# A change to a kernel

A Trainium2 kernel in raw Bass. Each change is traced through the code before it is run; then its result is given, and at the end why.

## The inputs

The reference program's inputs, by name, type and shape:

~~~text
L0_attn_states: float32 [4, 1024, 128]
L0_attn_Wq: float32 [128, 1024]
L0_attn_bq: float32 [1024]
L0_attn_Wk: float32 [128, 1024]
L0_attn_bk: float32 [1024]
L0_attn_Wv: float32 [128, 1024]
L0_attn_bv: float32 [1024]
L0_attn_Wo: float32 [1024, 128]
L0_attn_bo: float32 [128]
L0_ffn_q_w: float32 [128, 128]
L0_ffn_q_b: float32 [128]
L0_ffn_k_w: float32 [128, 64]
L0_ffn_k_b: float32 [64]
L0_ffn_v_w: float32 [128, 64]
L0_ffn_v_b: float32 [64]
L0_ffn_o_w: float32 [128, 128]
L0_ffn_o_b: float32 [128]
L0_ffn_router_w: float32 [128, 8]
L0_ffn_router_b: float32 [8]
L0_ffn_w1: float32 [8, 128, 256]
L0_ffn_b1: float32 [8, 256]
L0_ffn_w2: float32 [8, 256, 128]
L0_ffn_b2: float32 [8, 128]
~~~

## The kernel

This version passes the check below. Parts that the changes do not touch are left out, as marked.

~~~python
from contextlib import ExitStack
import concourse.bass as bass
from concourse import mybir
F32 = mybir.dt.float32
F16 = mybir.dt.float16
BF16 = mybir.dt.bfloat16
U32 = mybir.dt.uint32
ALU = mybir.AluOpType
ACT = mybir.ActivationFunctionType
AX = mybir.AxisListType
P = 128
B, S, D = 4, 1024, 128
T = S // P
NT = B * T
HALF = 512
H1, DH = 16, 64
PAIRS = H1 // 2
N1 = B * PAIRS
WSCALE = 64.0
H2, KD = 16, 4
LAT = H2 * KD
GH = 4
GROUPS = H2 // GH
# ... lines 24 to 27 left out
E, F = 8, 256
FC = F // P
EPS = 1e-5
# ... lines 31 to 40 left out
class Steps:
    def __init__(self, eng, sem, per=0, turn=0):
        self.eng, self.sem, self.n, self.turn = eng, sem, 0, turn
        self.base = turn * per
    def done(self, ins):
        self.n += 1
        ins.then_inc(self.sem, 1)
        return self.n
    def now(self, n=None):
        self.eng.wait_ge(self.sem, self.count(n))
    def count(self, n=None):
        return self.base + (self.n if n is None else n)
def upto(eng, sem, count):
    if not isinstance(count, int) or count > 0:
        eng.wait_ge(sem, count)
def build(nc, states, Wq, bq, Wk, bk, Wv, bv, Wo, bo, q_w, q_b, k_w, k_b, v_w, v_b, o_w, o_b,
          router_w, router_b, w1, b1, w2, b2, out):
    x_dram = states.rearrange("b (t p) d -> p (b t) d", p=P)
    out_dram = out.rearrange("b (t p) d -> p (b t) d", p=P)
# ... lines 60 to 62 left out
    with ExitStack() as ctx:
        def sb(name, shape, dt=F32):
            return ctx.enter_context(nc.sbuf_tensor(name, shape, dt))
        def sem(name):
            return ctx.enter_context(nc.semaphore(name))
        apart = sem("apart")
        def wait_apart(eng, semaphore, count):
            if not isinstance(count, int) or count > 0:
                eng.wait_ge(semaphore, count)
                eng.sem_inc(apart, 1)
        psum = ctx.enter_context(nc.psum_tensor("psum", [P, 8 * HALF], F32))
        def bank(n, count=1):
            return psum[:, n * HALF:(n + count) * HALF]
        X = sb("X", [P, NT, D])
        acc = sb("acc", [P, NT, D])
        hs = sb("hs", [P, NT, D])
        ident = sb("ident", [P, P])
        identb = sb("identb", [P, P], BF16)
        stats = sb("stats", [P, NT, 6])
        mv = sb("mv", [P, NT, 2])
        rstd = sb("rstd", [P, NT])
        mhalf = sb("mhalf", [P, NT])
        bo_b = sb("bo_b", [P, D])
        vb_b = sb("vb_b", [P, LAT])
        ob_b = sb("ob_b", [P, D])
        rb_b = sb("rb_b", [P, E])
        w_lat = sb("w_lat", [P, 2 * LAT])
        w_lat_in = sb("w_lat_in", [P, 2 * LAT])
# ... lines 91 to 108 stand in the diff
        W_all = a1.take(PAIRS * NSLOT * P // 2, F16).rearrange("p (n j c) -> p n j c", n=PAIRS, j=NSLOT)
        qk_bias = a1.take(2 * PAIRS).rearrange("p (t n) -> p t n", t=2)
        pick_bias = a1.take(P // 2, F16)
        ones = a1.take(DH)
        a0 = Arena(a1.at)
        w_in = a0.take(3 * H1 * DH).rearrange("p (t n) -> p t n", t=3)
        w_hi = a0.take(H1 * DH // 2, F16)
        bias_in = a0.take(2 * P).rearrange("p (t n) -> p t n", t=2)
        vbias = a0.take(H1 * DH)
        vb_hi = a0.take(H1 * DH // 2, F16)
# ... lines 119 to 125 stand in the diff
        def norm_stats(dve, steps, src, b):
            for t in range(T):
                steps.done(nc.vector.bn_stats(stats[:, b * T + t, :], src(t)))
            steps.now()
            for t in range(b * T, (b + 1) * T):
                last = nc.vector.bn_aggr(mv[:, t, :], stats[:, t, :])
            return last
        with nc.Block() as block:
            @block.sync
            def _(sp):
                for b in range(B):
# ... lines 137 to 143 stand in the diff
                    for at, src, step in ((0, q_b, HD), (LAT, k_b, KD)):
                        sp.dma_start(b_lat[at + d * H2:at + (d + 1) * H2, :],
                                     src.rearrange("(h r) -> h r", r=step)[:, d:d + 1], allow_slow_non_contiguous=True).then_inc(small_in, 16)
            @block.scalar
            def _(act):
# ... lines 149 to 155 left out
                for dst, src in ((bo_b, bo), (vb_b, v_b), (ob_b, o_b), (rb_b, router_b)):
                    act.dma_start(dst[:, :], src.partition_broadcast(P)).then_inc(small_in, 16)
                act.wait_ge(w_got, 48)
                for t, slot in enumerate((QSLOT, KSLOT, VSLOT)):
                    nc.scalar.activation(W_all[:, :, slot, :], w_in[:, t, :].rearrange("p (n c) -> p n c", n=PAIRS),
                                         ACT.Copy, scale=WSCALE).then_inc(whi_done, 1)
                act.wait_ge(b_got, 64)
                nc.scalar.activation(vb_hi[0:64, :], vbias[0:64, :], ACT.Copy, scale=WSCALE).then_inc(whi_done, 1)
                for b in range(B):
                    act.wait_ge(xt_ps, b + 1)
                    nc.scalar.copy(xT_all[:, b, 0, :], bank(2 * b, 2)).then_inc(xt_hi, 1)
                act.wait_ge(biasT_ps, 1)
                act.wait_ge(xt_lo, 1)
                nc.scalar.copy(qk_bias, bank(0)[:, 0:2 * PAIRS].rearrange("p (t n) -> p t n", t=2)).then_inc(a0s, 1)
                nc.scalar.copy(b1T[:, :], bank(0)[:, 2 * PAIRS:2 * PAIRS + E * FC]).then_inc(a0s, 1)
                act.wait_ge(small_in, 16 * SMALL)
                for t in range(2):
                    half = slice(t * LAT, (t + 1) * LAT)
                    nc.scalar.copy(w_lat[:, half].rearrange("p (d h) -> p d h", d=KD),
                                   w_lat_in[:, half].rearrange("p (h d) -> p d h", d=KD)).then_inc(a0s, 1)
                nc.scalar.copy(acc[:, :, :], bo_b[:, :].unsqueeze(1).to_broadcast([P, NT, D])).then_inc(a0s, 1)
                act.wait_ge(a0s, 5)
            @block.gpsimd
            def _(pool):
                nc.gpsimd.memset(ident[:, :], 0.0).then_inc(consts0, 1)
                pool.wait_ge(consts0, 1)
                nc.gpsimd.affine_select(out=ident[:, :], in_=ident[:, :], compare_op=ALU.not_equal, fill=1.0,
                                        base=0, pattern=[[-1, P]], channel_multiplier=1).then_inc(consts, 1)
                nc.gpsimd.memset(vbias, 0.0).then_inc(consts, 1)
                nc.gpsimd.memset(bias_in, 0.0).then_inc(consts, 1)
                nc.gpsimd.memset(mhalf[:, :], -0.5).then_inc(consts, 1)
                nc.gpsimd.memset(ones, 1.0).then_inc(consts, 1)
                pool.wait_ge(consts, 1)
                nc.gpsimd.tensor_copy(identb[:, :], ident[:, :]).then_inc(consts, 1)
                pool.wait_ge(consts, 6)
                for b in range(B):
                    now = slice(b * T, (b + 1) * T)
                    pool.wait_ge(mv0, b + 1)
                    nc.gpsimd.tensor_scalar(rstd[:, now], mv[:, now, 1], EPS, None, ALU.add).then_inc(p0, 1)
                    pool.wait_ge(p0, b + 1)
                    nc.gpsimd.tensor_tensor(rstd[:, now], rstd[:, now], mhalf[:, now], ALU.pow).then_inc(rstd0, 1)
            @block.vector
            def _(dve):
# ... lines 199 to 205 left out
                for b in range(B):
                    dve.wait_ge(x_in[b], 16)
                    norm_stats(dve, steps, lambda t: X[:, b * T + t, :], b).then_inc(mv0, 1)
# ... lines 209 to 218 left out
                nc.vector.scalar_tensor_tensor(
                    W_all[32:64, :, VSLOT + 2, :], vbias[32:64, :].rearrange("p (n c) -> p n c", n=PAIRS), WSCALE,
                    rows[32:64], ALU.mult, ALU.subtract).then_inc(wlo_done, 1)
# ... lines 222 to 227 left out
                for b in range(B):
                    dve.wait_ge(xt_hi, b + 1)
                    nc.vector.tensor_tensor(xT_all[:, b, 1, :], bank(2 * b, 2), xT_all[:, b, 0, :],
                                            ALU.subtract).then_inc(xt_lo, 1)
            @block.tensor
            def _(pe):
                pe.wait_ge(consts, 1)
                for b in range(B):
                    pe.wait_ge(xn0, b + 1)
                    for t in range(T):
                        last = nc.tensor.transpose(bank(2 * b, 2)[:, t * P:(t + 1) * P], hs[:, b * T + t, :], ident[:, :])
                    last.then_inc(xt_ps, 1)
                pe.wait_ge(b_got, 64)
                pe.wait_ge(xt_lo, 1)
                for t in range(2):
                    last = nc.tensor.transpose(bank(0)[:, t * PAIRS:(t + 1) * PAIRS], bias_in[0:PAIRS, t, :],
                                               ident[0:PAIRS, 0:PAIRS])
                pe.wait_ge(small_in, 16 * SMALL)
# ... lines 246 to 252 stand in the diff
        xT = a1b.take(S, F16).rearrange("p (h s) -> p h s", h=2)
        probs = [[a1b.take(w) for w in WIDTH] for _ in range(2)]
        q_hi = [[a1b.take(S // 2, F16) for _ in range(2)] for _ in range(2)]
        q_lo = [[a1b.take(S // 2, F16) for _ in range(2)] for _ in range(2)]
# ... lines 257 to 291 left out
        with nc.Block() as block:
            @block.sync
            def _(sp):
                def load_inputs(n):
                    if not isinstance(n, int) or n > 0:
                        sp.wait_ge(qk_done, 2 * n)
                    at = bass.ds(n % PAIRS, 1)
# ... lines 299 to 329 left out
            def _(pe):
                def project(n, j):
# ... lines 332 to 336 left out
                    for half in range(2):
                        passes = ((0, 0), (0, 1), (1, 0))
# ... lines 339 to 342 left out
                def values(n):
                    pe.wait_ge(wv_in, 16 * (n + 1))
                    pe.wait_ge(xt_in, 16 * (n + 1))
                    for t in range(T):
                        if t in (0, T // 2):
                            upto(pe, den_read, 2 * n - 3 + 2 * t // T)
                        tok = slice(t * P, (t + 1) * P)
# ... lines 350 to 355 left out
                def scores(s, g, par):
                    for kt, q0, n, c in CAUSAL[g]:
                        k = k_hl[par][s][:, kt * P:(kt + 1) * P]
                        nc.tensor.matmul(SC[s][:, c:c + n], k, q_hi[par][s][:, q0:q0 + n], start=True, stop=False,
                                         skip_group_check=True)
# ... lines 361 to 380 left out
                def output(n):
                    pe.wait_ge(ctx_ready, n + 1)
                    pe.wait_ge(wo_in, 16 * (n + 1))
                    for t in range(T):
                        last = nc.tensor.matmul(PJ[:, t * P:(t + 1) * P], ctxT[:, t * P:(t + 1) * P], w_o,
                                                start=True, stop=True)
                    last.then_inc(wo_done, 1)
# ... lines 388 to 489 left out
            def _(pool):
# ... lines 491 to 493 left out
                def mask(i, s, g):
                    wait_apart(pool, exp_done, 10 * i + 2 * g + s + 1)
                    tiles = probs[s][g].rearrange("p (a c) -> p a c", a=2)[:, :, 0:P]
# ... lines 497 to 512 left out
            def _(dve):
# ... lines 514 to 526 left out
                def normalise(n, steps):
                    for half in range(2):
                        dve.wait_ge(den_done, 2 * n + half + 1)
                        now = slice(half * HALF, (half + 1) * HALF)
# ... lines 531 to 541 left out
                def pair(i, par, first=False, last=False):
# ... lines 543 to 552 left out
                    for s in range(2):
                        steps.now(n0 + 1 + s)
                        v = sum_lo[s][:, 3 * P:]
                        nc.vector.tensor_tensor(v, v, probs[s][0][:, 7 * P:], ALU.add).then_inc(lo_summed, 1)
# ... lines 557 to 578 left out
                    for s in range(2):
                        v = sum_hi[s][:, 2 * P:]
                        steps.now(n0 + 9 + s)
                        ins = nc.vector.tensor_tensor(v, v, probs[s][4][:, 2 * P:], ALU.add)
# ... lines 583 to 587 left out
                low_part(0, 0, 0)
                low_part(0, 1, 0)
                each_pair(dve, pair)
                steps = Steps(dve, d1, D1, N1)
# ... lines 592 to 597 stand in the diff
        k_rows = [a2.take(GH * S // 2, BF16).rearrange("p (j t) -> p j t", j=GH) for _ in range(2)]
        kpm_rows = [a2.take(GH * S // 2, BF16).rearrange("p (j t) -> p j t", j=GH) for _ in range(2)]
        v_cols = [a2.take(T * GH * 32).rearrange("p (t j c) -> p t j c", t=T, j=GH) for _ in range(2)]
        ow_rows = [a2.take(D) for _ in range(2)]
# ... lines 602 to 624 left out
        def wide(row, count=T):
            return row.unsqueeze(1).to_broadcast([P, count, row.shape[-1]])
        def batch(v, b):
            return v[:, b * T:(b + 1) * T, :]
        with nc.Block() as block:
            @block.vector
            def _(dve):
                steps = Steps(dve, d2)
                def moments(src, b, turn):
                    at = 2 * b + turn
                    slot = (at % B) * T
# ... lines 636 to 643 left out
                def normed(dst, src, b, turn):
                    slot = ((2 * b + turn) % B) * T
                    dve.wait_ge(rstd2, 2 * b + turn + 1)
                    for t in range(T):
                        last = nc.vector.tensor_scalar(dst[:, t, :], src[:, t, :], mv[:, slot + t, 0:1],
                                                       rstd[:, slot + t:slot + t + 1], ALU.subtract, ALU.mult)
                    return last
# ... lines 651 to 686 left out
            def _(pool):
                def inverse_deviation(b, turn):
                    at = 2 * b + turn
                    now = slice((at % B) * T, (at % B + 1) * T)
# ... lines 691 to 733 left out
            def _(act):
# ... lines 735 to 749 left out
                def queries_keys(b):
# ... lines 751 to 760 left out
                    nc.scalar.activation(qk[m], bank(4, 2), ACT.Identity, bias=b_lat[:, 0:1]).then_inc(qk_ready, 1)
                    nc.scalar.activation(qk_part[m][0], bank(4, 2), ACT.Identity, bias=b_lat[:, 0:1]
                                         ).then_inc(part_ready[0], 1)
                def parts(b):
                    m = b % 2
                    act.wait_ge(kpm_ready, b + 1)
                    nc.scalar.copy(kpm_part[m][0], kpm).then_inc(kpm_part_ready[0], 1)
                    act.wait_ge(rest_ready, b + 1)
                    nc.scalar.copy(qk_part[m][1], qk_rest).then_inc(part_ready[1], 1)
                    act.wait_ge(kpm_rest_ready, b + 1)
                    nc.scalar.copy(kpm_part[m][1], kpm_rest).then_inc(kpm_part_ready[1], 1)
# ... lines 772 to 775 left out
            def _(pe):
                for b in range(B):
# ... lines 778 to 790 left out
                        pe.wait_ge(lv_ready, b - 1)
                    for t in range(T):
                        last = nc.tensor.matmul(bank(6 + m)[:, t * LAT:(t + 1) * LAT], hsT[m][:, t * P:(t + 1) * P], w_lv[:, :],
                                                start=True, stop=True, skip_group_check=True)
# ... lines 795 to 800 stand in the diff
                    m = b % 2
                    for c in range(PARTS):
                        sp.wait_ge(part_ready[c], b + 1)
                        sp.dma_start(q_dram[b, c, :, :], qk_part[m][c][0:LAT, :]).then_inc(parts_out[m], 16)
                        sp.dma_start(k_dram[b, c, :, :, :].rearrange("c r t -> r c t"), thrice(qk_part[m][c][LAT:, :])
                                     ).then_inc(parts_out[m], 16)
                        sp.wait_ge(kpm_part_ready[c], b + 1)
                        sp.dma_start(kpm_dram[b, c, :, :, :].rearrange("c r t -> r c t"), thrice(kpm_part[m][c][LAT:, :])
                                     ).then_inc(parts_out[m], 16)
                for m in range(2):
                    sp.wait_ge(parts_out[m], 16 * BATCH_DMAS * B // 2)
# ... lines 812 to 832 left out
        q_clear, v_ready, t_done, e_done, lpv_done = (sem("q_clear"), sem("v_ready"), sem("t_done"), sem("e_done"),
                                                      sem("lpv_done"))
# ... lines 835 to 843 left out
        def unit(n, u):
            m = AHEAD + 2 * u
            return n + m // UNITS, m % UNITS
        def batch_tiles(v, n, first, count):
            if isinstance(n, int):
                at = (n // GROUPS) * T + first
                return v[:, at:at + count, :]
            return v[:, bass.ds((n // GROUPS) * T + first, count), :]
        with nc.Block() as block:
            @block.sync
            def _(sp):
# ... lines 855 to 862 left out
                def load_ow(n, par):
                    at = (n % GROUPS) * GH * KD
                    for j in range(GH):
                        row = at + j * KD
                        src = o_w[row:row + KD, :] if isinstance(n, int) else o_w[bass.ds(row, KD), :]
                        sp.dma_start(ow_rows[par][32 * j:32 * j + KD, :], src).then_inc(ow_in[par], 16)
# ... lines 869 to 886 left out
            def _(pool):
                def take_values(n, par):
                    at = (n % GROUPS) * GH * KD
# ... lines 890 to 893 left out
                def turn(n, par):
                    pool.wait_ge(v_ready, n)
                    wait_apart(pool, t_done, 64 * (n - 1))
                    nc.gpsimd.memset(q_rows[par][MAXROW:MAXROW + PARTS * GH, :, :].rearrange("p j t -> p (j t)").bitcast(F32),
                                     0.0).then_inc(q_clear, 1)
                    pool.wait_ge(q_clear, n - 1)
                    pool.wait_ge(lpv_done, STEPS3 * (n - 1))
# ... lines 901 to 906 stand in the diff
            @block.tensor
            def _(pe):
                def scores(n, par, u, j):
                    half, kt, at = u // T, u % T, GH * u + j
# ... lines 911 to 914 left out
                def values(n, par, u):
                    half, kt = u // T, u % T
# ... lines 917 to 1049 left out
            def _(dve):
# ... lines 1051 to 1104 left out
                def add(n, h):
                    dve.wait_ge(proj3_done, 2 * n + h + 1)
                    upto(dve, proj3_added, 2 * n + h)
                    v = batch_tiles(acc, n, 4 * h, 4)
                    nc.vector.tensor_tensor(v, PO.rearrange("p (t c) -> p t c", t=4), v, ALU.add).then_inc(proj3_added, 1)
# ... lines 1110 to 1176 left out
                group(N2 - 1, 1, last=True)
                read_outputs(N2 - 1, 1)
                end = Steps(dve, d3s, 3, 1)
                invert(N2 - 1, 1, end)
# ... lines 1181 to 1259 stand in the diff
                step(nc.vector.tensor_reduce(row_sum, logits, AX.X, ALU.add))
                step(nc.vector.reciprocal(row_rcp, row_sum))
                step(nc.vector.tensor_tensor(logits, logits, over_e(row_rcp), ALU.mult))
                for t in range(NT):
# ... lines 1264 to 1269 left out
                step(nc.vector.scalar_tensor_tensor(row_sum, sorted8[:, :, 0], 1e-8, sorted8[:, :, 1], ALU.add, ALU.add))
                step(nc.vector.reciprocal(row_rcp, row_sum))
                for k, dst in ((0, c_tok), (1, picked)):
                    step(nc.vector.tensor_tensor(dst, wide(iota_e[:, :], NT), over_e(index_f[:, :, k]), ALU.is_equal))
# ... lines 1274 to 1442 stand in the diff
        "L0_ffn_w2", "L0_ffn_b2"]
def kernel(**inputs):
    import numpy as np
    from concourse import bacc
# ... lines 1447 to 1457 left out
~~~

## The check

Each version is built for the chip and then run in the instruction-level simulator with its race detector on. The run must end, and the outputs must be finite and agree with the reference within bounds. A version can fail by a data race, a semaphore race, a deadlock, NaN or inf, wrong values, a read of memory that it has not written, or a refusal by the build. The simulator fills memory that was never written with NaN and refuses most reads of bytes that still belong to an earlier tile. The race detector takes semaphore waits and drains, with what follows from them, as order. Queue order serves between TensorE's matmuls and transposes, except in the row-tile case below; on another engine it does not order a compute instruction's write after an earlier compute instruction's read, whatever the distance. It also counts as data races, when nothing orders them, two engines on one PSUM bank and 32-partition quadrant, reads included; two matmuls from different row tiles of one tiling mode into one bank and quadrant; and two Pool instructions in which different Q7 cores both read or both write the same 16 partitions, the cores being counted from each operand's start partition. A wait on an engine's compute instruction covers its earlier compute instructions. Most reads of SBUF or PSUM bytes last written under another tensor's name are refused, padding included.

## Change 1, to the kernel above

~~~diff
--- before.py
+++ after.py
@@ -91,18 +91,18 @@
         b_lat = sb("b_lat", [P, 1])
         w_lv = sb("w_lv", [P, LAT])
         w_router = sb("w_router", [P, E])
-        b2_sb = sb("b2_sb", [P, D])
         b1_in = sb("b1_in", [P, P])
         b1T = sb("b1T", [P, E * FC])
         iota_e = sb("iota_e", [P, E])
-        arena = sb("arena", [P, 37300])
+        ARENA, TOP = 37300, 2 * E * F
+        arena = sb("arena", [P, ARENA])
         class Arena:
-            def __init__(self, at=0):
-                self.at = at
+            def __init__(self, at=0, end=ARENA - TOP):
+                self.at, self.end = at, end
             def take(self, words, dt=F32):
                 v = arena[:, self.at:self.at + words]
                 self.at += words
-                assert self.at <= 37300, self.at
+                assert self.at <= self.end, self.at
                 return v if dt == F32 else v.bitcast(dt)
         a1 = Arena()
         xT_all = a1.take(B * S, F16).rearrange("p (b h s) -> p b h s", b=B, h=2)
@@ -119,7 +119,7 @@
         x_in = [sem(f"x_in{b}") for b in range(B)]
         small_in, w_got, b_got = sem("small_in"), sem("w_got"), sem("b_got")
         consts0, consts = sem("consts0"), sem("consts")
-        SMALL = 4 + 6 + 2 * KD
+        SMALL = 4 + 5 + 2 * KD
         d0, p0, a0s = sem("d0"), sem("p0"), sem("a0s")
         rstd0, xn0, xt_ps, xt_hi, xt_lo = sem("rstd0"), sem("xn0"), sem("xt_ps"), sem("xt_hi"), sem("xt_lo")
         biasT_ps, whi_done, wlo_done, mv0 = sem("biasT_ps"), sem("whi_done"), sem("wlo_done"), sem("mv0")
@@ -137,7 +137,7 @@
                     sp.dma_start(X[:, b * T:(b + 1) * T, :], x_dram[:, b * T:(b + 1) * T, :]).then_inc(x_in[b], 16)
                 HD = D // H2
                 for dst, src in ((w_lat_in[:, 0:LAT], q_w.rearrange("d (h r) -> d h r", r=HD)[:, :, 0:KD]),
-                                 (w_lat_in[:, LAT:], k_w), (w_lv[:, :], v_w), (w_router[:, :], router_w), (b2_sb[0:E, :], b2),
+                                 (w_lat_in[:, LAT:], k_w), (w_lv[:, :], v_w), (w_router[:, :], router_w),
                                  (b1_in[0:E * FC, :], b1.rearrange("e (c f) -> (e c) f", c=FC))):
                     sp.dma_start(dst, src).then_inc(small_in, 16)
                 for d in range(KD):
@@ -246,7 +246,7 @@
                 last = nc.tensor.transpose(bank(0)[:, 2 * PAIRS:2 * PAIRS + E * FC], b1_in[0:E * FC, :],
                                            ident[0:E * FC, 0:E * FC])
                 last.then_inc(biasT_ps, 1)
-        a1b = Arena(a1.at)
+        a1b = Arena(a1.at, ARENA)
         w_qk = a1b.take(4 * P // 2, F16).rearrange("p (j c) -> p j c", j=4)
         w_v = a1b.take(3 * P // 2, F16).rearrange("p (j c) -> p j c", j=3)
         w_o = a1b.take(D)
@@ -592,6 +592,10 @@
                 steps.base -= 2
                 normalise(N1 - 1, steps)
                 add_output(N1 - 1)
+        top = Arena(ARENA - TOP, ARENA)
+        w1_in = top.take(E * F).rearrange("p (e f) -> p e f", e=E)
+        w1_parts = top.take(E * F, F16).rearrange("p (e h f) -> p e h f", e=E, h=2)
+        w1_got, w1_split = sem("w1_got"), sem("w1_split")
         a2 = Arena()
         lat_vals = a2.take(NT * LAT).rearrange("p (t c) -> p t c", t=NT)
         q_rows = [a2.take(GH * S // 2, BF16).rearrange("p (j t) -> p j t", j=GH) for _ in range(2)]
@@ -795,6 +799,7 @@
                     last.then_inc(lv_ps, 1)
             @block.sync
             def _(sp):
+                sp.dma_start(w1_in, w1.rearrange("e d f -> d e f")).then_inc(w1_got, 16)
                 def thrice(v):
                     return v.unsqueeze(1).to_broadcast([LAT, PARTS, S])
                 for b in range(B):
@@ -901,6 +906,12 @@
                     take_values(n, par)
                 for n in range(2):
                     take_values(n, n)
+                pool.wait_ge(w1_got, 16)
+                nc.gpsimd.tensor_scalar(w1_in, w1_in, WSCALE, None, ALU.mult).then_inc(w1_split, 1)
+                pool.wait_ge(w1_split, 1)
+                nc.gpsimd.tensor_copy(w1_parts[:, :, 0, :], w1_in).then_inc(w1_split, 1)
+                pool.wait_ge(w1_split, 2)
+                nc.gpsimd.tensor_tensor(w1_parts[:, :, 1, :], w1_in, w1_parts[:, :, 0, :], ALU.subtract).then_inc(w1_split, 1)
                 with pool.Fori(1, N2 // 2) as k:
                     for par in range(2):
                         turn(2 * k + par, par)
@@ -1181,79 +1192,242 @@
                 normalise(N2 - 1, 1, end)
                 turn_outputs(end)
                 add(N2 - 1, 1)
-        def tiles(v, b, count=T, first=0):
-            return v[:, bass.ds(b * T + first, count), :]
         a4 = Arena()
         mT = a4.take(B * S, F16).rearrange("p (h t) -> p h t", h=2)
-        w1_parts = a4.take(E * F, F16).rearrange("p (e h f) -> p e h f", e=E, h=2)
+        mT_b = [a4.take(S) for _ in range(2)]
         cw = a4.take(E * NT).rearrange("p (e t) -> p e t", e=E)
         c_tok = a4.take(NT * E).rearrange("p (t e) -> p t e", t=NT)
-        a4k = a4.at
-        w1_in = a4.take(E * F).rearrange("p (e f) -> p e f", e=E)
-        m_b = a4.take(S).rearrange("p (t d) -> p t d", t=T)
-        mT_b = a4.take(S)
         logits = a4.take(NT * E).rearrange("p (t e) -> p t e", t=NT)
         sorted8 = a4.take(NT * E).rearrange("p (t e) -> p t e", t=NT)
         index8 = a4.take(NT * E, U32).rearrange("p (t e) -> p t e", t=NT)
         index_f = a4.take(NT * 2).rearrange("p (t k) -> p t k", t=NT)
         picked = a4.take(NT * E).rearrange("p (t e) -> p t e", t=NT)
         row_top, row_sum, row_rcp = (a4.take(NT) for _ in range(3))
-        w1_got, hi4, lo4, m_ready, mT_ps, mT_ready, lg_ps, lg_ready = (
-            sem("w1_got"), sem("hi4"), sem("lo4"), sem("m_ready"), sem("mT_ps"), sem("mT_ready"), sem("lg_ps"),
-            sem("lg_ready"))
-        mhi_ready, mlo_ready, w1hi, exp4, cen4, d4 = (sem("mhi_ready"), sem("mlo_ready"), sem("w1hi"), sem("exp4"),
-                                                      sem("cen4"), sem("d4"))
+        shift = a4.take(NT)
+        w1_e = [a4.take(F, F16).rearrange("p (h f) -> p h f", h=2) for _ in range(2)]
+        w2_e = [a4.take(FC * D).rearrange("p (c d) -> p c d", c=FC) for _ in range(2)]
+        act_e = [[a4.take(S) for _ in range(FC)] for _ in range(2)]
+        c_rows = a4.take(S)
+        b2_pad = a4.take(D)
+        HP = [bank(0, 2), bank(2, 2)]
+        YP = [bank(4, 2), bank(6, 2)]
+        mT_ps, mT_ready, mhi_ready, mlo_ready = sem("mT_ps"), sem("mT_ready"), sem("mhi_ready"), sem("mlo_ready")
+        lg_ps, lg_ready, exp4, cen4, d4, cw_ready = (sem("lg_ps"), sem("lg_ready"), sem("exp4"), sem("cen4"), sem("d4"),
+                                                     sem("cw_ready"))
+        w1_ready = [sem(f"w1_ready{m}") for m in range(2)]
+        w2_ready = [sem(f"w2_ready{m}") for m in range(2)]
+        h_done, gelu_done, y_done, y_added = sem("h_done"), sem("gelu_done"), sem("y_done"), sem("y_added")
+        cT_ps, cT_ready, b2_done, b2_added, pad4 = sem("cT_ps"), sem("cT_ready"), sem("b2_done"), sem("b2_added"), sem("pad4")
+        stats5, pow5, rstd5, normed5, out_ready, d5 = (sem("stats5"), sem("pow5"), sem("rstd5"), sem("normed5"),
+                                                       sem("out_ready"), sem("d5"))
+        dve_normed5, b2_in, stored = sem("dve_normed5"), sem("b2_in"), sem("stored")
+        N4 = E * B
+        BIASES_AT = 2 * B - 1
+        HT = T // 2
         def over_e(col):
             return col.unsqueeze(2).to_broadcast([P, NT, E])
         with nc.Block() as block:
             @block.sync
             def _(sp):
-                sp.dma_start(w1_in, w1.rearrange("e d f -> d e f")).then_inc(w1_got, 16)
-                sp.wait_ge(w1_got, 16)
+                def load(e, par):
+                    sp.dma_start(w1_e[par], w1_parts[:, bass.ds(e, 1), :, :].rearrange("p a h f -> p (a h) f")
+                                 ).then_inc(w1_ready[par], 16)
+                    src = w2[bass.ds(e, 1), :, :].rearrange("a (c p) d -> p (a c) d", p=P)
+                    sp.dma_start(w2_e[par], src).then_inc(w2_ready[par], 16)
+                for e in range(2):
+                    load(e, e)
+                sp.wait_ge(pad4, 2)
+                sp.dma_start(b2_pad[0:E, :], b2).then_inc(b2_in, 16)
+                with sp.Fori(1, E // 2) as k:
+                    for par in range(2):
+                        sp.wait_ge(y_done, B * (2 * k + par - 1))
+                        load(2 * k + par, par)
+                for b in range(B):
+                    now = slice(b * T, (b + 1) * T)
+                    sp.wait_ge(out_ready, b + 1)
+                    sp.dma_start(out_dram[:, now, :], X[:, now, :]).then_inc(stored, 16)
+                sp.wait_ge(stored, 16 * B)
             @block.tensor
             def _(pe):
-                with pe.Fori(0, B) as b:
-                    pe.wait_ge(m_ready, b + 1)
+                def turn_inputs(b):
+                    if b >= 2:
+                        pe.wait_ge(lg_ready, b - 1)
                     for t in range(T):
-                        last = nc.tensor.transpose(bank(0, 2)[:, t * P:(t + 1) * P], m_b[:, t, :], ident[:, :])
+                        last = nc.tensor.transpose(YP[b % 2][:, t * P:(t + 1) * P], acc[:, b * T + t, :], ident[:, :])
                     last.then_inc(mT_ps, 1)
-                    pe.wait_ge(mT_ready, b + 1)
+                def route(b):
+                    pe.wait_ge(mhi_ready, b + 1)
                     for t in range(T):
-                        last = nc.tensor.matmul(bank(2)[:, t * E:(t + 1) * E], mT_b[:, t * P:(t + 1) * P], w_router[:, :],
-                                                start=True, stop=True, skip_group_check=True)
+                        last = nc.tensor.matmul(YP[b % 2][:, t * E:(t + 1) * E], mT_b[b % 2][:, t * P:(t + 1) * P],
+                                                w_router[:, :], start=True, stop=True, skip_group_check=True)
                     last.then_inc(lg_ps, 1)
-                    pe.wait_ge(mhi_ready, b + 1)
-                    pe.wait_ge(lg_ready, b + 1)
+                def hidden(e, par, b, first):
+                    n = B * e + b
+                    if b == 0:
+                        pe.wait_ge(w1_ready[par], 16 * (e // 2 + 1))
+                    if isinstance(e, int) and e == 0:
+                        pe.wait_ge(mlo_ready, b + 1)
+                    for c in range(FC):
+                        if not first:
+                            pe.wait_ge(gelu_done, FC * (n - 1) + c + 1)
+                        for half in range(2):
+                            tok = slice(b * S + half * HALF, b * S + (half + 1) * HALF)
+                            passes = ((0, 0), (0, 1), (1, 0))
+                            for m, (w, x) in enumerate(passes):
+                                last = nc.tensor.matmul(HP[c][:, half * HALF:(half + 1) * HALF],
+                                                        w1_e[par][:, w, c * P:(c + 1) * P], mT[:, x, tok],
+                                                        start=(m == 0), stop=(m == 2))
+                        last.then_inc(h_done, 1)
+                def output(n, par, slot):
+                    pe.wait_ge(gelu_done, FC * (n + 1))
+                    if isinstance(n, int) and n < 2:
+                        pe.wait_ge(lg_ready, n + 3)
+                    else:
+                        pe.wait_ge(y_added, n - 1)
+                    pe.wait_ge(w2_ready[par], 16 * (n // (2 * B) + 1))
+                    for t in range(T):
+                        for c in range(FC):
+                            last = nc.tensor.matmul(YP[slot][:, t * P:(t + 1) * P], act_e[slot][c][:, t * P:(t + 1) * P],
+                                                    w2_e[par][:, c, :], start=(c == 0), stop=(c == FC - 1))
+                    last.then_inc(y_done, 1)
+                def biases():
+                    pe.wait_ge(b2_in, 16)
+                    for b in range(B):
+                        slot = YP[(b + 1) % 2]
+                        if b < 2:
+                            pe.wait_ge(y_added, BIASES_AT + b - 1)
+                        else:
+                            pe.wait_ge(b2_added, b - 1)
+                        if b == 0:
+                            pe.wait_ge(cw_ready, 1)
+                        for t in range(T):
+                            last = nc.tensor.transpose(slot[0:E, t * P:(t + 1) * P], c_tok[:, b * T + t, :], ident[:, :])
+                        last.then_inc(cT_ps, 1)
+                        pe.wait_ge(cT_ready, b + 1)
+                        for t in range(T):
+                            last = nc.tensor.matmul(slot[:, t * P:(t + 1) * P], c_rows[:, t * P:(t + 1) * P], b2_pad,
+                                                    start=True, stop=True)
+                        last.then_inc(b2_done, 1)
+                    pe.wait_ge(b2_added, B)
+                def expert(e, par):
+                    for b in range(B):
+                        hidden(e, par, b, False)
+                        output(B * e + b - 1, par if b > 0 else 1 - par, (b - 1) % 2)
+                turn_inputs(0)
+                turn_inputs(1)
+                route(0)
+                hidden(0, 0, 0, True)
+                turn_inputs(2)
+                route(1)
+                hidden(0, 0, 1, False)
+                turn_inputs(3)
+                route(2)
+                route(3)
+                output(0, 0, 0)
+                hidden(0, 0, 2, False)
+                output(1, 0, 1)
+                hidden(0, 0, 3, False)
+                output(2, 0, 0)
+                expert(1, 1)
+                biases()
+                with pe.Fori(1, E // 2) as k:
+                    for par in range(2):
+                        expert(2 * k + par, par)
+                output(N4 - 1, 1, 1)
             @block.scalar
             def _(act):
-                with act.Fori(0, B) as b:
+                def inputs(b):
                     act.wait_ge(mT_ps, b + 1)
-                    nc.scalar.copy(mT_b, bank(0, 2)).then_inc(mT_ready, 1)
-                    nc.scalar.copy(mT[:, 0, bass.ds(b * S, S)], bank(0, 2)).then_inc(mhi_ready, 1)
-                    act.wait_ge(mlo_ready, b + 1)
-                    act.wait_ge(lg_ps, b + 1)
-                act.wait_ge(w1_got, 16)
-                nc.scalar.activation(w1_parts[:, :, 0, :], w1_in, ACT.Copy, scale=WSCALE).then_inc(w1hi, 1)
+                    if b >= 2:
+                        act.wait_ge(lg_ps, b - 1)
+                        act.wait_ge(mlo_ready, b - 1)
+                    nc.scalar.copy(mT_b[b % 2], YP[b % 2]).then_inc(mT_ready, 1)
+                    nc.scalar.copy(mT[:, 0, b * S:(b + 1) * S], YP[b % 2]).then_inc(mhi_ready, 1)
+                def unit(e, b):
+                    n = B * e + b
+                    for c in range(FC):
+                        if c == 0 and (not isinstance(n, int) or n >= 2):
+                            act.wait_ge(y_done, n - 1)
+                        wait_apart(act, h_done, FC * n + c + 1)
+                        at = FC * e + c
+                        bias = b1T[:, at:at + 1] if isinstance(e, int) else b1T[:, bass.ds(at, 1)]
+                        nc.scalar.activation(act_e[b % 2][c], HP[c], ACT.Gelu, scale=1.0 / WSCALE, bias=bias
+                                             ).then_inc(gelu_done, 1)
+                def normed(b):
+                    act.wait_ge(rstd5, 2 * b + 2)
+                    for t in range(b * T, b * T + HT):
+                        last = nc.scalar.activation(hs[:, t, :], hs[:, t, :], ACT.Identity, scale=rstd[:, t:t + 1],
+                                                    bias=shift[:, t:t + 1])
+                    last.then_inc(normed5, 1)
+                inputs(0)
+                inputs(1)
+                unit(0, 0)
+                inputs(2)
+                unit(0, 1)
+                inputs(3)
                 act.wait_ge(cen4, 1)
                 nc.scalar.activation(logits, logits, ACT.Exp).then_inc(exp4, 1)
+                unit(0, 2)
+                unit(0, 3)
+                for b in range(B):
+                    unit(1, b)
+                for b in range(B):
+                    act.wait_ge(cT_ps, b + 1)
+                    act.wait_ge(pad4, 2)
+                    if b > 0:
+                        act.wait_ge(b2_done, b)
+                    nc.scalar.copy(c_rows[0:E, :], YP[(b + 1) % 2][0:E, :]).then_inc(cT_ready, 1)
+                with act.Fori(2, E) as e:
+                    for b in range(B):
+                        unit(e, b)
+                for b in range(B):
+                    normed(b)
+            @block.gpsimd
+            def _(pool):
+                nc.gpsimd.memset(c_rows, 0.0).then_inc(pad4, 1)
+                nc.gpsimd.memset(b2_pad, 0.0).then_inc(pad4, 1)
+                for b in range(B):
+                    now = slice(b * T, (b + 1) * T)
+                    pool.wait_ge(stats5, b + 1)
+                    nc.gpsimd.tensor_scalar(shift[:, now], mv[:, now, 0], -1.0, None, ALU.mult).then_inc(pow5, 1)
+                    nc.gpsimd.tensor_scalar(rstd[:, now], mv[:, now, 1], EPS, None, ALU.add).then_inc(pow5, 1)
+                    pool.wait_ge(pow5, 2 * b + 2)
+                    nc.gpsimd.tensor_tensor(rstd[:, now], rstd[:, now], mhalf[:, now], ALU.pow).then_inc(rstd5, 1)
+                    pool.wait_ge(rstd5, 2 * b + 1)
+                    nc.gpsimd.tensor_tensor(shift[:, now], shift[:, now], rstd[:, now], ALU.mult).then_inc(rstd5, 1)
             @block.vector
             def _(dve):
-                with dve.Fori(0, B) as b:
-                    nc.vector.tensor_copy(m_b, tiles(acc, b)).then_inc(m_ready, 1)
-                    dve.wait_ge(mhi_ready, b + 1)
-                    nc.vector.tensor_tensor(mT[:, 1, bass.ds(b * S, S)], mT_b, mT[:, 0, bass.ds(b * S, S)],
-                                            ALU.subtract).then_inc(mlo_ready, 1)
-                    dve.wait_ge(lg_ps, b + 1)
-                    nc.vector.tensor_tensor(tiles(logits, b), bank(2)[:, 0:T * E].rearrange("p (t e) -> p t e", t=T),
-                                            wide(rb_b[:, :]), ALU.add).then_inc(lg_ready, 1)
-                dve.wait_ge(w1hi, 1)
-                nc.vector.scalar_tensor_tensor(w1_parts[:, :, 1, :], w1_in, WSCALE, w1_parts[:, :, 0, :],
-                                               ALU.mult, ALU.subtract)
-                dve.wait_ge(lg_ready, B)
                 steps = Steps(dve, d4)
                 def step(ins):
                     steps.done(ins)
                     steps.now()
+                def low(b):
+                    dve.wait_ge(mhi_ready, b + 1)
+                    nc.vector.tensor_tensor(mT[:, 1, b * S:(b + 1) * S], mT_b[b % 2], mT[:, 0, b * S:(b + 1) * S],
+                                            ALU.subtract).then_inc(mlo_ready, 1)
+                def take_logits(b):
+                    dve.wait_ge(lg_ps, b + 1)
+                    nc.vector.tensor_tensor(batch(logits, b), YP[b % 2][:, 0:T * E].rearrange("p (t e) -> p t e", t=T),
+                                            wide(rb_b[:, :]), ALU.add).then_inc(lg_ready, 1)
+                def add(e, b):
+                    n = B * e + b
+                    dve.wait_ge(y_done, n + 1)
+                    if not isinstance(n, int) or n >= B:
+                        dve.wait_ge(y_added, n - B + 1)
+                    for t in range(b * T, (b + 1) * T):
+                        c = cw[:, e, t:t + 1] if isinstance(e, int) else cw[:, bass.ds(e, 1), t]
+                        last = nc.vector.scalar_tensor_tensor(hs[:, t, :], YP[b % 2][:, (t % T) * P:(t % T + 1) * P], c,
+                                                              hs[:, t, :], ALU.mult, ALU.add)
+                    last.then_inc(y_added, 1)
+                low(0)
+                low(1)
+                take_logits(0)
+                low(2)
+                take_logits(1)
+                low(3)
+                take_logits(2)
+                take_logits(3)
+                dve.wait_ge(lg_ready, B)
                 step(nc.vector.tensor_reduce(row_top, logits, AX.X, ALU.max))
                 nc.vector.tensor_tensor(logits, logits, over_e(row_top), ALU.subtract).then_inc(cen4, 1)
                 dve.wait_ge(exp4, 1)
@@ -1274,169 +1448,44 @@
                     step(nc.vector.tensor_tensor(dst, dst, over_e(sorted8[:, :, k]), ALU.mult))
                 step(nc.vector.tensor_tensor(c_tok, c_tok, picked, ALU.add))
                 step(nc.vector.tensor_scalar(row_rcp, row_rcp, 0.3, None, ALU.mult))
-                step(nc.vector.tensor_tensor(c_tok, c_tok, over_e(row_rcp), ALU.mult))
+                nc.vector.tensor_tensor(c_tok, c_tok, over_e(row_rcp), ALU.mult).then_inc(cw_ready, 1)
+                dve.wait_ge(cw_ready, 1)
                 step(nc.vector.tensor_copy(cw.rearrange("p e t -> p t e"), c_tok))
-        a4b = Arena(a4k)
-        w1_e = [a4b.take(F, F16).rearrange("p (h f) -> p h f", h=2) for _ in range(2)]
-        w2_e = [a4b.take(FC * D).rearrange("p (c d) -> p c d", c=FC) for _ in range(2)]
-        act_e = [[a4b.take(S) for _ in range(FC)] for _ in range(2)]
-        c_rows = a4b.take(S)
-        HP = [bank(0, 2), bank(2, 2)]
-        YP = [bank(4, 2), bank(6, 2)]
-        w1_ready = [sem(f"w1_ready{m}") for m in range(2)]
-        w2_ready = [sem(f"w2_ready{m}") for m in range(2)]
-        h_done, gelu_done, y_done, y_added = sem("h_done"), sem("gelu_done"), sem("y_done"), sem("y_added")
-        cT_ps, cT_ready, b2_done, b2_added = sem("cT_ps"), sem("cT_ready"), sem("b2_done"), sem("b2_added")
-        N4 = E * B
-        with nc.Block() as block:
-            @block.sync
-            def _(sp):
-                def load(e, par):
-                    sp.dma_start(w1_e[par], w1_parts[:, bass.ds(e, 1), :, :].rearrange("p a h f -> p (a h) f")
-                                 ).then_inc(w1_ready[par], 16)
-                    src = w2[bass.ds(e, 1), :, :].rearrange("a (c p) d -> p (a c) d", p=P)
-                    sp.dma_start(w2_e[par], src).then_inc(w2_ready[par], 16)
-                def next_load(e, par):
-                    sp.wait_ge(y_done, B * (e - 1))
-                    load(e, par)
-                for e in range(2):
-                    load(e, e)
-                with sp.Fori(1, E // 2) as k:
-                    for par in range(2):
-                        next_load(2 * k + par, par)
-            @block.tensor
-            def _(pe):
-                def hidden(e, par, b, first):
-                    n = B * e + b
-                    if b == 0:
-                        pe.wait_ge(w1_ready[par], 16 * (e // 2 + 1))
-                    for c in range(FC):
-                        if not first:
-                            pe.wait_ge(gelu_done, FC * (n - 1) + c + 1)
-                        for half in range(2):
-                            tok = slice(b * S + half * HALF, b * S + (half + 1) * HALF)
-                            passes = ((0, 0), (0, 1), (1, 0))
-                            for m, (w, x) in enumerate(passes):
-                                last = nc.tensor.matmul(HP[c][:, half * HALF:(half + 1) * HALF],
-                                                        w1_e[par][:, w, c * P:(c + 1) * P], mT[:, x, tok],
-                                                        start=(m == 0), stop=(m == 2))
-                        last.then_inc(h_done, 1)
-                def output(n, par, slot):
-                    pe.wait_ge(gelu_done, FC * (n + 1))
-                    if not isinstance(n, int) or n >= 2:
-                        pe.wait_ge(y_added, n - 1)
-                    pe.wait_ge(w2_ready[par], 16 * (n // (2 * B) + 1))
-                    for t in range(T):
-                        for c in range(FC):
-                            last = nc.tensor.matmul(YP[slot][:, t * P:(t + 1) * P], act_e[slot][c][:, t * P:(t + 1) * P],
-                                                    w2_e[par][:, c, :], start=(c == 0), stop=(c == FC - 1))
-                    last.then_inc(y_done, 1)
-                def expert(e, par, first=False):
-                    for b in range(B):
-                        hidden(e, par, b, first and b == 0)
-                        if b > 0:
-                            output(B * e + b - 1, par, (b - 1) % 2)
-                        elif not first:
-                            output(B * e - 1, 1 - par, 1)
-                for e in range(2):
-                    expert(e, e, first=(e == 0))
-                with pe.Fori(1, E // 2) as k:
-                    for par in range(2):
-                        expert(2 * k + par, par)
-                output(N4 - 1, 1, 1)
-                for b in range(B):
-                    if b > 0:
-                        pe.wait_ge(cT_ready, b)
-                    for t in range(T):
-                        last = nc.tensor.transpose(HP[0][0:E, t * P:(t + 1) * P], c_tok[:, b * T + t, :], ident[:, :])
-                    last.then_inc(cT_ps, 1)
-                    pe.wait_ge(cT_ready, b + 1)
-                    if b < 2:
-                        pe.wait_ge(y_added, N4 - 1 + b)
-                    else:
-                        pe.wait_ge(b2_added, b - 1)
-                    for t in range(T):
-                        last = nc.tensor.matmul(YP[b % 2][:, t * P:(t + 1) * P], c_rows[0:E, t * P:(t + 1) * P],
-                                                b2_sb[0:E, :], start=True, stop=True)
-                    last.then_inc(b2_done, 1)
-            @block.scalar
-            def _(act):
-                def unit(e, b):
-                    n = B * e + b
-                    for c in range(FC):
-                        if c == 0 and (not isinstance(n, int) or n >= 2):
-                            act.wait_ge(y_done, n - 1)
-                        wait_apart(act, h_done, FC * n + c + 1)
-                        at = FC * e + c
-                        bias = b1T[:, at:at + 1] if isinstance(e, int) else b1T[:, bass.ds(at, 1)]
-                        nc.scalar.activation(act_e[b % 2][c], HP[c], ACT.Gelu, scale=1.0 / WSCALE, bias=bias
-                                             ).then_inc(gelu_done, 1)
+                def finish(b):
+                    dve.wait_ge(rstd5, 2 * b + 1)
+                    for t in range(b * T + HT, (b + 1) * T):
+                        last = nc.vector.tensor_scalar(hs[:, t, :], hs[:, t, :], mv[:, t, 0:1], rstd[:, t:t + 1],
+                                                       ALU.subtract, ALU.mult)
+                    last.then_inc(dve_normed5, 1)
+                    dve.wait_ge(dve_normed5, b + 1)
+                    dve.wait_ge(normed5, b + 1)
+                    nc.vector.tensor_tensor(batch(X, b), batch(X, b), batch(hs, b), ALU.add).then_inc(out_ready, 1)
                 for e in range(2):
                     for b in range(B):
-                        unit(e, b)
-                with act.Fori(2, E) as e:
-                    for b in range(B):
-                        unit(e, b)
-                for b in range(B):
-                    act.wait_ge(cT_ps, b + 1)
-                    if b > 0:
-                        act.wait_ge(b2_done, b)
-                    nc.scalar.copy(c_rows[0:E, :], HP[0][0:E, :]).then_inc(cT_ready, 1)
-            @block.vector
-            def _(dve):
-                def add(e, b):
-                    n = B * e + b
-                    dve.wait_ge(y_done, n + 1)
-                    if not isinstance(n, int) or n >= B:
-                        dve.wait_ge(y_added, n - B + 1)
-                    for t in range(b * T, (b + 1) * T):
-                        c = cw[:, e, t:t + 1] if isinstance(e, int) else cw[:, bass.ds(e, 1), t]
-                        last = nc.vector.scalar_tensor_tensor(hs[:, t, :], YP[b % 2][:, (t % T) * P:(t % T + 1) * P], c,
-                                                              hs[:, t, :], ALU.mult, ALU.add)
-                    last.then_inc(y_added, 1)
-                for b in range(B):
-                    add(0, b)
-                with dve.Fori(1, E) as e:
+                        if e == 1 and b == B - 1:
+                            for k in range(B):
+                                dve.wait_ge(b2_done, k + 1)
+                                dve.wait_ge(y_added, BIASES_AT)
+                                v = batch(hs, k)
+                                nc.vector.tensor_tensor(v, YP[(k + 1) % 2].rearrange("p (t d) -> p t d", t=T), v, ALU.add
+                                                        ).then_inc(b2_added, 1)
+                            dve.wait_ge(b2_added, B)
+                        add(e, b)
+                with dve.Fori(2, E - 1) as e:
                     for b in range(B):
                         add(e, b)
                 for b in range(B):
-                    dve.wait_ge(b2_done, b + 1)
+                    add(E - 1, b)
                     dve.wait_ge(y_added, N4 - B + b + 1)
-                    v = hs[:, b * T:(b + 1) * T, :]
-                    nc.vector.tensor_tensor(v, YP[b % 2].rearrange("p (t d) -> p t d", t=T), v, ALU.add
-                                            ).then_inc(b2_added, 1)
-        stats5, pow5, rstd5, out_ready, d5 = sem("stats5"), sem("pow5"), sem("rstd5"), sem("out_ready"), sem("d5")
-        stored = sem("stored")
-        with nc.Block() as block:
-            @block.vector
-            def _(dve):
-                steps = Steps(dve, d5)
-                for b in range(B):
-                    norm_stats(dve, steps, lambda t: hs[:, b * T + t, :], b).then_inc(stats5, 1)
-                for b in range(B):
-                    dve.wait_ge(rstd5, b + 1)
                     for t in range(b * T, (b + 1) * T):
-                        last = nc.vector.tensor_scalar(hs[:, t, :], hs[:, t, :], mv[:, t, 0:1], rstd[:, t:t + 1],
-                                                       ALU.subtract, ALU.mult)
-                    steps.done(last)
+                        steps.done(nc.vector.bn_stats(stats[:, t, :], hs[:, t, :]))
                     steps.now()
-                    now = slice(b * T, (b + 1) * T)
-                    nc.vector.tensor_tensor(X[:, now, :], X[:, now, :], hs[:, now, :], ALU.add).then_inc(out_ready, 1)
-            @block.gpsimd
-            def _(pool):
-                for b in range(B):
-                    now = slice(b * T, (b + 1) * T)
-                    pool.wait_ge(stats5, b + 1)
-                    nc.gpsimd.tensor_scalar(rstd[:, now], mv[:, now, 1], EPS, None, ALU.add).then_inc(pow5, 1)
-                    pool.wait_ge(pow5, b + 1)
-                    nc.gpsimd.tensor_tensor(rstd[:, now], rstd[:, now], mhalf[:, now], ALU.pow).then_inc(rstd5, 1)
-            @block.sync
-            def _(sp):
-                for b in range(B):
-                    now = slice(b * T, (b + 1) * T)
-                    sp.wait_ge(out_ready, b + 1)
-                    sp.dma_start(out_dram[:, now, :], X[:, now, :]).then_inc(stored, 16)
-                sp.wait_ge(stored, 16 * B)
+                    for t in range(b * T, (b + 1) * T):
+                        last = nc.vector.bn_aggr(mv[:, t, :], stats[:, t, :])
+                    last.then_inc(stats5, 1)
+                    if b > 0:
+                        finish(b - 1)
+                finish(B - 1)
 _INS = ["L0_attn_states", "L0_attn_Wq", "L0_attn_bq", "L0_attn_Wk", "L0_attn_bk", "L0_attn_Wv", "L0_attn_bv",
         "L0_attn_Wo", "L0_attn_bo", "L0_ffn_q_w", "L0_ffn_q_b", "L0_ffn_k_w", "L0_ffn_k_b", "L0_ffn_v_w",
         "L0_ffn_v_b", "L0_ffn_o_w", "L0_ffn_o_b", "L0_ffn_router_w", "L0_ffn_router_b", "L0_ffn_w1", "L0_ffn_b1",
~~~

### Trace

1. The hunks, in order.
- 91: `b2_sb` goes. `Arena` gets `end = 37300 - 4096 = 33204` words by default.
- 119, 137: `SMALL` drops by one, together with the `b2` DMA on `small_in`.
- 246: `a1b` may use the whole arena.
- 592: `top` holds `w1_in` (words 33204 to 35252) and `w1_parts` (35252 to 37300); semaphores `w1_got`, `w1_split`.
- 795: SP loads `w1_in` in the third block.
- 901: Pool scales and splits `w1` in the fourth block.
- 1181: new `a4` layout; the router, expert and final blocks merge. Transposes, logits and bias work use `YP` (banks 4 to 7), hidden uses `HP` (banks 0 to 3).
- 1274: `cw_ready`, `finish`, bias adds inside the expert loop.

2. Space. `a4` in words: `mT` 4096, `mT_b` 2048, six of 256 (`cw`, `c_tok`, `logits`, `sorted8`, `index8`, `picked`) 1536, `index_f` 64, rows and `shift` 128, `w1_e` 512, `w2_e` 512, `act_e` 4096, `c_rows` 1024, `b2_pad` 128. Total 14144, below 33204. The totals of `a1`, `a0`, `a2` need left-out lines. All views carry the one name `arena`. The SP DMA list now has 5 entries, matching `4 + 5 + 2 * KD`.

3. The Pool split. `pool.wait_ge(w1_got, 16)` precedes the in-place multiply; `w1_split` 1 precedes the copy, 2 precedes the subtract. All operands start at partition 0 in SBUF, so each Q7 core keeps its 16 partitions. No `wait_ge(w1_split, 3)` is printed. The reader, SP's `load`, is in the next block; the DMA into `w1_in` likewise follows `a1b`'s users by a block boundary. Both rest on the block end, whose code is not printed.

4. `YP[0]` at the start. `turn_inputs(0)` writes banks 4, 5; `mT_ps` 1. ACT `inputs(0)` waits on it and copies twice; `mhi_ready` 1 covers the `mT_b` copy too. `route(0)` waits `mhi_ready` 1 and writes bank 4; `take_logits(0)` waits `lg_ps` 1. `low(0)` reads only SBUF. `turn_inputs(2)` waits `lg_ready` 1, and `turn_inputs(3)` waits 2. `inputs(2)` rewrites `mT_b[0]` after `lg_ps` 1 and `mlo_ready` 1, its two readers. `output(0)` waits `lg_ready` 3, `output(1)` waits 4: the last readers of `YP[0]`, `YP[1]`. Each bank has one engine at a time here.

5. A cycle in the opening? ACT order: `inputs(3)`, wait `cen4`, Exp, `unit(0, 2)`. `cen4` needs `lg_ready` 4, so `route(3)`, which needs only `mhi_ready` 4. PE `hidden(0,0,1)` needs `gelu_done` 1, 2 from `unit(0, 0)`, issued before `inputs(2)`. `turn_inputs(3)` needs `take_logits(1)`, behind `low(2)`, which needs `inputs(2)`, which needs `turn_inputs(2)`, already issued. `output(0)` needs `gelu_done` 2; `unit(0, 2)` needs `y_done` 1 and `hidden(0,0,2)`, which needs `gelu_done` 3, 4 from `unit(0, 1)`. `output(2)` needs `add(0, 0)`, behind Exp. Every wait can be met.

6. `biases()` on PE. `expert(1, 1)` issues outputs n = 3, 4, 5, 6, so `y_done` is 7 = `BIASES_AT`. Output 5 used `YP[1]`, output 6 `YP[0]`. b = 0: slot `YP[1]`, wait `y_added` 6 (add n = 5). b = 1: slot `YP[0]`, wait 7 (add n = 6). b = 2, 3: `b2_added` 1, 2, the DVE reads of the same slot. The matmuls wait `cT_ready`, so ACT's read of `slot[0:E]` ends first. DVE waits `b2_done` k + 1 and `y_added` 7 before touching `batch(hs, k)`; DVE reaches this after n = 0..6, and `add(1, 3)` needs output 7, issued after `biases()`. ACT's `unit(1, 3)` needs `y_done` 6 and `hidden` n = 7, both before `biases()`. `pe.wait_ge(b2_added, B)` protects both slots from output 7. The counts agree.

7. `c_rows` and `b2_pad`. Pool zeroes both, `pad4` 2. SP waits `pad4` 2 before the `b2` DMA; ACT waits it before its copy; PE inherits it through `b2_in` and `cT_ready`. All 128 rows are written before the K = 128 matmul. ACT's rewrite for b > 0 waits `b2_done` b. Do these new bytes overlap something live? They lie at words 12992 to 14144, shared with nothing in this block, since `a4b` is gone.

8. Weight reloads. k = 1, par = 0: wait `y_done` 4, so output n = 3 is done. It is the last reader of `w2_e[0]` (par `1 - par`), and it follows `hidden` n = 3 on PE, whose matmuls complete in program order (the Trainium skill, "PSUM — Partial Sum Buffer"). par = 1: `y_done` 8, output 7. Last, k = 3, par = 1: 24, output 23, expert 5. Each `w*_ready[par]` has one DMA in flight, since the next load waits on outputs that waited on the earlier count. In `Fori`, `output(7)` waits `w2_ready[1]` 16 · (7 // 8 + 1) = 16, and after it `output(31)` waits 64, four loads.

9. Removed block ends. `cw`: written under `step`, which waits, before `add`. `c_tok` for PE: `cw_ready`. `mT` low half: `mlo_ready` at e = 0. Is `hs` rewritten in place without a wait? `add` for n ≥ 4 waits `y_added` n − 3; after the bias adds, `b2_added` 4. `bn_stats` follows `y_added` 29 + b; `bn_aggr` follows `steps.now()`. In the opening, `low(b)` writes fresh halves; `take_logits` reads `YP` and `rb_b`, loaded in block one. DVE loop `Fori(2, 7)` plus `add(7, b)` gives n = 8..31.

10. The final norm, Pool. b = 0: wait `stats5` 1; `shift` and `rstd` written, `pow5` 2; wait 2; pow, `rstd5` 1; wait 1; multiply, `rstd5` 2. b = 3: `pow5` 8, `rstd5` 7 then 8. The last multiply writes `shift` after its own write, covered by `pow5`. Slices differ per batch.

11. `normed(b)` waits `rstd5` 2b + 2 and writes tiles bT..bT+3; `finish(b)` waits 2b + 1 and writes bT+4..bT+7. Both write after `bn_stats` reads, through `steps.now()`, `stats5`, `rstd5`. DVE reads `rstd` while Pool also only reads it. The sum waits `dve_normed5` and `normed5`. ACT computes `x·rstd − mean·rstd`, the same as DVE's form; scale and bias as `[128, 1]` pointers are allowed (the Trainium skill, "ScalarE: Activation LUTs"). SP stores after `out_ready`. `finish(0)` needs `normed(0)`, after `unit(7, 3)`, which needs `y_done` 30 and thus adds up to n = 27; no cycle.

12. Values. Pool gives `hi = f16(64·w)` and `lo = 64·w − hi`, as before; mixed fp32 and fp16 inputs go through the fp32 path. Zero rows add nothing to the bias matmul. In the merged last block every matmul group opens with `start=True` and closes before the next in its bank. The order of adding `b2` only changes rounding.

13. Weighing. No printed line shows a fault. Open points are unseen: the arena totals against 33204, and the block end covering the third `w1_split` increment. The riskiest new access is the reuse of `YP` by `biases()`, closed by `pe.wait_ge(y_added, BIASES_AT + b - 1)` and `pe.wait_ge(b2_added, B)`. The version is expected to pass.

Verdict before the run: it passes the check (chance of passing: 70 in 100).

### Result

The version failed with a data race.

~~~text
RaceCondition: Serialization hazard (Pool instruction with Q7 core 4 writing SBUF partitions 64-79 then Pool instruction with Q7 core 0 writing SBUF partitions 64-79): the earlier instruction is Pool instruction #451 and engine Pool is only synchronized with Pool instructions through #450 when the current instruction issues; two Q7 cores both reading, or both writing, the same 16 SBUF partitions at the same time can corrupt data and hang the Pool engine (seen on trn2 hardware). Make the Pool engine wait for the earlier instruction's completion before it issues the current one.
Earlier instruction:
I-3581 :  PL TensorTensor wait:S[w1_split]>=2 out=[dt.float16@arena_set+70760:[[74600, 128], [512, 8], [1, 256]]] in=[dt.float32@arena_set+33204:[[37300, 128], [1, 2048]], dt.float16@arena_set+70504:[[74600, 128], [512, 8], [1, 256]]] op=AluOpType.subtract  update:S[w1_split]++1
Current instruction:
I-3596 :  PL Memset out=[dt.float32@arena_set+2389248:[[37300, 12], [1, 2048]]] mode=Const constant=0  update:S[q_clear]++1
~~~

## Trying a fix

Both instructions are on Pool. The earlier, #451, is the `subtract` into `w1_parts[:, :, 1, :]`: it starts at partition 0, so Q7 core 4 writes partitions 64-79. The current one is the `memset` in `turn`: 2389248 = 64 · 37300 + 2048, so its operand starts at partition 64 and core 0 writes 64-79. Pool last waited for `w1_split` 2, which covers #450. Before the memset stand only waits on `v_ready` and `t_done`, neither of which follows the subtract. The added subtract, with no wait after it, set the fault off. Step 3 noted the missing wait but compared only the three split instructions. A repair can order #451 before the loop; one wait there covers every later Pool instruction. The other added Pool code starts at partition 0 throughout and needs none.

~~~diff
--- before.py
+++ after.py
@@ -913,4 +913,5 @@
                 pool.wait_ge(w1_split, 2)
                 nc.gpsimd.tensor_tensor(w1_parts[:, :, 1, :], w1_in, w1_parts[:, :, 0, :], ALU.subtract).then_inc(w1_split, 1)
+                pool.wait_ge(w1_split, 3)
                 with pool.Fori(1, N2 // 2) as k:
                     for par in range(2):
~~~

The three split instructions raise `w1_split` to exactly 3, so the wait is met and Pool knows #451 complete before the first memset. It waits on Pool's own work alone and adds no cycle, and no bytes move. The remaining risk is a second fault that this one hid, in the merged last block: the shared `YP` banks, the bias adds or the final norm. Their printed counts agree, which leaves passing likely. Chance of passing: 82 in 100.

The patched version passed the check.

The run confirms the wait and shows no second fault; the patched version was not run on a chip. The fault is cured: the wait orders the subtract before the memset. "core 0 writes 64-79" is too wide: the memset's 12 partitions are 64-75, in core 0's group. That neither wait "follows the subtract" rests partly on left-out lines, though the message supports it.

## Why change 1 failed

The rule comes from the check: two unordered Pool instructions race when different Q7 cores both read or both write the same 16 partitions, cores being counted from each operand's start partition, even where the bytes are disjoint. Before the change, `pool.wait_ge(v_ready, n)` likely covered the preceding `take_values`, whose body is left out.

The message says that such a pair can corrupt data and hang the Pool engine, as seen on trn2 hardware. The Trainium skill, "GPSIMD Engine Reference", agrees that consecutive Pool instructions are no barrier between cores.

The trace in hindsight. Step 3 saw the gap and closed it wrongly. It noted "No `wait_ge(w1_split, 3)` is printed", then considered only the data reader in the next block. "All operands start at partition 0 in SBUF, so each Q7 core keeps its 16 partitions" holds for the three new instructions alone.

No step visited the next Pool instruction, the printed memset in `turn`. Its slice `[MAXROW:MAXROW + PARTS * GH]` starts at a partition offset, and its two waits name `v_ready` and `t_done`, not `w1_split`. The value of `MAXROW` is left out, but a start at partition 16 or above conflicts with a 128-partition write, so the pair deserved to rank as the main risk.

Step 13 is false in "No printed line shows a fault", and also in calling the reuse of `YP` by `biases()` the riskiest new access. The counts in steps 2, 6, 8, 10 and 11 recount correctly.

To carry over. When a change inserts Pool instructions, compare them with the Pool instructions before and after them, as far as no wait or drain yet orders the pair, including the first trip of a following loop. If different Q7 cores, counted from each operand's start partition, both read or both write the same 16 partitions, find a wait or a drain between the two that covers the earlier one, even when the bytes are disjoint. A wait on a Pool compute instruction also covers the earlier compute ones.
